# Second-layer edge sums kept node-major, with per-tile transposes before the closing matmul and the closing ScalarE work interleaved with them

A Trainium2 kernel in raw Bass, reviewed for correctness before it was run.

## The reference

~~~python
import numpy as np
import jax
import jax.numpy as jnp
def _softmax(x, axis=-1):
    return jax.nn.softmax(x, axis=axis)
def _gelu(x):
    return jax.nn.gelu(x, approximate=True)
def _silu(x):
    return jax.nn.silu(x)
def _sigmoid(x):
    return jax.nn.sigmoid(x)
def _layernorm(x, axis=-1, eps=1e-05):
    m = jnp.mean(x, axis=axis, keepdims=True)
    v = jnp.var(x, axis=axis, keepdims=True)
    return (x - m) / jnp.sqrt(v + eps)
def _scatter_add(tgt, idx, src, axis=0):
    return tgt.at[idx].add(src)
def _segment_sum(src, seg, n):
    return jax.ops.segment_sum(src, seg, n)
kernel_name = 'mk_gnn_resnorm_d2_gnn_r8_118ed0'
def setup_inputs(seed: int=0):
    np.random.seed(seed)
    _w = jnp.asarray
    def _rec_inputs():
        import jax
        import jax.numpy as jnp
        _gk = jax.random.key(seed)
        x = -0.0002117 + 1 * jax.random.normal(jax.random.fold_in(_gk, 1), (6250, 256), jnp.float32)
        _s = jax.random.randint(jax.random.fold_in(_gk, 2), (50000,), 0, 6250, jnp.int32)
        _d = jax.random.randint(jax.random.fold_in(_gk, 3), (50000,), 0, 6250, jnp.int32)
        _loop = jnp.arange(6250, dtype=jnp.int32)
        src = jnp.concatenate([_s, _d, _loop])
        dst = jnp.concatenate([_d, _s, _loop])
        _o = jnp.argsort(dst, stable=True)
        src = src[_o]
        dst = dst[_o]
        edge_weight = jax.random.uniform(jax.random.fold_in(_gk, 13), (106250,), jnp.float32, 0.0, 0.999998)
        edge_weight_n2 = jax.random.uniform(jax.random.fold_in(_gk, 14), (106250,), jnp.float32, 0.0, 0.999998)
        return (x, src, dst, edge_weight, edge_weight_n2)
    x, src, dst, edge_weight, edge_weight_n2 = _rec_inputs()
    def _L0_gnn_setup():
        import jax, jax.numpy as jnp
        import numpy as np
        N_NODES = 12500
        N_EDGES = 100000
        DIM = 256
        EPS = 1e-05
        key = jax.random.key(seed)
        ks = jax.random.split(key, 12)
        H = DIM
        s = 1.0 / np.sqrt(H)
        s2 = 1.0 / np.sqrt(2 * H)
        return {'feat': jax.random.normal(ks[0], (N_NODES, DIM), dtype=jnp.float32), 'src': jax.random.randint(ks[1], (N_EDGES,), 0, N_NODES, dtype=jnp.int32), 'dst': jax.random.randint(ks[2], (N_EDGES,), 0, N_NODES, dtype=jnp.int32), 'iw': jax.random.uniform(ks[3], (N_EDGES,), dtype=jnp.float32), 'ow': jax.random.uniform(ks[4], (N_EDGES,), dtype=jnp.float32), 'gamma': jnp.ones((DIM,), jnp.float32), 'beta': jnp.zeros((DIM,), jnp.float32), 'W_in': jax.random.uniform(ks[5], (H, H), jnp.float32, -s, s), 'b_in': jax.random.uniform(ks[6], (H,), jnp.float32, -s, s), 'W_out': jax.random.uniform(ks[7], (H, H), jnp.float32, -s, s), 'b_out': jax.random.uniform(ks[8], (H,), jnp.float32, -s, s), 'W_x2i': jax.random.uniform(ks[9], (2 * H, 2 * H), jnp.float32, -s2, s2), 'b_x2i': jax.random.uniform(ks[10], (2 * H,), jnp.float32, -s2, s2), 'W_h2h': jax.random.uniform(ks[11], (H, 2 * H), jnp.float32, -s, s)}
    _L0_gnn_all = _L0_gnn_setup()
    _L0_gnn_in = {k: v for k, v in _L0_gnn_all.items() if k in ('gamma', 'beta', 'W_in', 'b_in', 'W_out', 'b_out', 'W_x2i', 'b_x2i', 'W_h2h')}
    del _L0_gnn_all
    def _L1_gnn_setup():
        import jax, jax.numpy as jnp
        import numpy as np
        N = 12500
        E = 400000
        F_IN = 256
        F_OUT = 256
        def _spmm(edge_index, edge_weight, x, n):
            dst, src = (edge_index[0], edge_index[1])
            msg = edge_weight[:, None] * x[src]
            return jax.ops.segment_sum(msg, dst, num_segments=n)
        key = jax.random.key(seed)
        k1, k2, k3, k4, k5 = jax.random.split(key, 5)
        feature = jax.random.normal(k1, (N, F_IN), dtype=jnp.float32)
        edge_index = jax.random.randint(k2, (2, E), 0, N)
        edge_weight = jax.random.uniform(k3, (E,), dtype=jnp.float32)
        stdv = 1.0 / np.sqrt(F_OUT)
        weight = jax.random.uniform(k4, (F_IN, F_OUT), dtype=jnp.float32, minval=-stdv, maxval=stdv)
        bias = jax.random.uniform(k5, (F_OUT,), dtype=jnp.float32, minval=-stdv, maxval=stdv)
        return {'feature': feature, 'edge_weight': edge_weight, 'weight': weight, 'bias': bias, 'edge_index': edge_index, 'mode': 2}
    _L1_gnn_all = _L1_gnn_setup()
    _L1_gnn_in = {k: v for k, v in _L1_gnn_all.items() if k in ('weight', 'bias')}
    del _L1_gnn_all
    return {'x': x, 'src': src, 'dst': dst, 'edge_weight': edge_weight, 'edge_weight_n2': edge_weight_n2, 'L0_gnn_gamma': _L0_gnn_in['gamma'], 'L0_gnn_beta': _L0_gnn_in['beta'], 'L0_gnn_W_in': _L0_gnn_in['W_in'], 'L0_gnn_b_in': _L0_gnn_in['b_in'], 'L0_gnn_W_out': _L0_gnn_in['W_out'], 'L0_gnn_b_out': _L0_gnn_in['b_out'], 'L0_gnn_W_x2i': _L0_gnn_in['W_x2i'], 'L0_gnn_b_x2i': _L0_gnn_in['b_x2i'], 'L0_gnn_W_h2h': _L0_gnn_in['W_h2h'], 'L1_gnn_weight': _L1_gnn_in['weight'], 'L1_gnn_bias': _L1_gnn_in['bias']}
def reference(x, src, dst, edge_weight, edge_weight_n2, L0_gnn_gamma, L0_gnn_beta, L0_gnn_W_in, L0_gnn_b_in, L0_gnn_W_out, L0_gnn_b_out, L0_gnn_W_x2i, L0_gnn_b_x2i, L0_gnn_W_h2h, L1_gnn_weight, L1_gnn_bias):
    import jax
    import jax.numpy as jnp
    def _L0_gnn_ref(feat, src, dst, iw, ow, gamma, beta, W_in, b_in, W_out, b_out, W_x2i, b_x2i, W_h2h):
        import jax, jax.numpy as jnp
        import numpy as np
        N_NODES = 12500
        N_EDGES = 100000
        DIM = 256
        EPS = 1e-05
        N = feat.shape[0]
        num_steps = 1
        mean = jnp.mean(feat, axis=0)
        var = jnp.var(feat, axis=0)
        h = (feat - mean) * jax.lax.rsqrt(var + EPS) * gamma + beta
        for _ in range(num_steps):
            feat_in = h @ W_in + b_in
            feat_out = h @ W_out + b_out
            a_in = jax.ops.segment_sum(feat_in[src] * iw[:, None], dst, num_segments=N)
            a_out = jax.ops.segment_sum(feat_out[dst] * ow[:, None], src, num_segments=N)
            a = jnp.concatenate((a_in, a_out), axis=1)
            xi = a @ W_x2i + b_x2i
            hh = h @ W_h2h
            i_i, i_n = jnp.split(xi, 2, axis=1)
            h_i, h_n = jnp.split(hh, 2, axis=1)
            input_gate = jax.nn.sigmoid(i_i + h_i)
            new_gate = jnp.tanh(i_n + h_n)
            h = new_gate + input_gate * (h - new_gate)
        return h
    def _L1_gnn_ref(feature, edge_weight, weight, bias, edge_index, mode):
        import jax, jax.numpy as jnp
        import numpy as np
        N = 12500
        E = 400000
        F_IN = 256
        F_OUT = 256
        def _spmm(edge_index, edge_weight, x, n):
            dst, src = (edge_index[0], edge_index[1])
            msg = edge_weight[:, None] * x[src]
            return jax.ops.segment_sum(msg, dst, num_segments=n)
        if mode in (1, 2):
            feature = feature - jnp.mean(feature, axis=0, keepdims=True)
        if mode == 2:
            std = jnp.std(feature, axis=0, ddof=1) + 0.0001
            feature = feature / std
        support = _spmm(edge_index, edge_weight, feature, feature.shape[0])
        output = support @ weight
        return output + bias
    edge_index = jnp.stack([src, dst])
    x = _layernorm(x + _L0_gnn_ref(x, src, dst, edge_weight, edge_weight_n2, L0_gnn_gamma, L0_gnn_beta, L0_gnn_W_in, L0_gnn_b_in, L0_gnn_W_out, L0_gnn_b_out, L0_gnn_W_x2i, L0_gnn_b_x2i, L0_gnn_W_h2h), axis=-1)
    x = _layernorm(x + _L1_gnn_ref(x, edge_weight, L1_gnn_weight, L1_gnn_bias, edge_index, 2), axis=-1)
    return x
_drawn_inputs = setup_inputs
def setup_inputs(seed=0):
    import zlib
    import numpy as np
    out = dict(_drawn_inputs(seed))
    spreads = {'L0_gnn_gamma': (1.0, 0.2), 'L0_gnn_beta': (0.0, 0.1)}
    factors = {'L0_gnn_b_x2i': 8.0}
    for name, (base, spread) in spreads.items():
        noise = np.random.default_rng([zlib.crc32(name.encode()), seed]).standard_normal(out[name].shape)
        drawn = base * np.exp(spread * noise) if base else spread * noise
        out[name] = jnp.asarray(drawn.astype(out[name].dtype))
    for name, factor in factors.items():
        out[name] = (out[name] * factor).astype(out[name].dtype)
    return out
~~~

## The kernel before

This version passed the check below.

Parts that the change does not touch are left out, as marked.

~~~python
import concourse.bass as bass
import concourse.mybir as mybir
from contextlib import ExitStack
P = 128
N, D, E = 6250, 256, 106250
NT = -(-N // P)
NTP = NT + 1
FULL = N // P
TAIL = N - FULL * P
CPG = 4
GE = CPG * P
NG = -(-(E // GE + NT) // 8) * 8
NG_PLAIN = -(-(-(-E // GE)) // 8) * 8
NC = NG * CPG
NM = NG_PLAIN * CPG
NX = NC - NM
UR = 256
NU = E // UR + NT
RW = 4
SUMS = 258
MW = 260
MROWS = NU * UR + NG * GE - E
SPAN = 6
SPANS = FULL // SPAN
FIRST = 20
GATES = 3
RING = 4
LAST_ROWS = 11
LAST_HOTS = 6
LAST_SUMS = 3
NCH = -(-(E // P + NT) // (4 * CPG)) * 4 * CPG
DEST_BITS = 10
FIRST_END = E // P
EPS = 1e-5
F32 = mybir.dt.float32
I32 = mybir.dt.int32
ALU = mybir.AluOpType
ACT = mybir.ActivationFunctionType
AX = mybir.AxisListType
# ... lines 40 to 60 left out
def gnn_program(nc, x, src, dst, edge_weight, edge_weight_n2, gamma, beta, w_in, b_in, w_out, b_out,
                w_x2i, b_x2i, w_h2h, w_l1, b_l1, out):
    ctx = ExitStack()
    with ctx:
        def sb(name, shape, dt=F32):
            return ctx.enter_context(nc.sbuf_tensor(name, shape, dt))
        def dram(name, shape, dt=F32):
            return nc.dram_tensor(name, shape, dt, kind="Internal").ap()
        class Semaphores(dict):
            def __missing__(self, name):
                self[name] = ctx.enter_context(nc.semaphore(name))
                return self[name]
        S = Semaphores()
# ... lines 74 to 79 left out
        gate_rows = dram("gate_rows", [NT * P, 3 * D])
        node_a = sb("node_a", [P, NTP, D])
        node_c = sb("node_c", [P, NTP, MW])
        X_AT = RING * CPG * MW + 2 * NC
        work = sb("work", [P, X_AT + 4160])
        def area(at, shape, dt=F32):
            n = 1
            for d in shape:
# ... lines 88 to 91 left out
            elif len(shape) == 3:
                v = v.rearrange("p (a b c) -> p a b c", b=shape[1], c=shape[2])
            return v if dt == F32 else v.bitcast(dt)
        flat_c = node_c[:, :, :].rearrange("p t d -> p (t d)")
        def part_c(k, n=1):
# ... lines 97 to 109 left out
        slot, src_id = slot_f.bitcast(I32), src_f.bitcast(I32)
        raw_si, raw_di = area(0, [NC], I32), area(NC, [NC], I32)
        raw_place = slot_f
        raw = [area(2 * NC, [NC]), half_unit, area(X_AT - 2 * NC, [NC]), area(X_AT - NC, [NC])]
        carried = columns[:, 4 * D + 3 * NC:4 * D + 7 * NC].rearrange("p (c k) -> p c k", k=RW)
        back = columns[:, 0:4 * NU].rearrange("p (c k) -> p c k", k=2)
        wx = sb("wx", [P, 4, 2 * D])
        wh = sb("wh", [P, 2, 2 * D])
        back_id = wh[:, :, :].rearrange("p k n -> p (k n)").bitcast(I32)[:, 0:2 * NU]
        w1 = sb("w1", [P, 2, D])
        gamma_b, beta_b, b1_b = sb("gamma_b", [P, D]), sb("beta_b", [P, D]), sb("b1_b", [P, D])
        bias_b = sb("bias_b", [P, 4 * D])
# ... lines 122 to 124 left out
        dev = sb("dev", [P, 2])
        ident, ones, upper = sb("ident", [P, P]), sb("ones", [P, P]), sb("upper", [P, P])
        iota = sb("iota", [P, P])
        iota_w = sb("iota_w", [P, NTP])
# ... lines 129 to 153 left out
        bn6, mv, rstd = sb("bn6", [P, 2, 6]), sb("mv", [P, 4, 2]), sb("rstd", [P, 4, 1])
        mv_all, rstd_all = kept[:, 0:2 * NT].rearrange("p (t k) -> p t k", k=2), kept[:, 2 * NT:3 * NT]
        big = area(0, [RING, CPG, MW])
        hot_at = RING * CPG * MW
        hot = area(hot_at, [2, CPG, P])
        hot_b = [area(hot_at + 1024 + k * GE, [CPG, P]) for k in range(2)] + [v.rearrange("p (a b) -> p a b", b=P) for v in (bio_b, bx_b)]
        hot_w = area(hot_at + 1024, [2, CPG, P])
        hot_ahead = area(hot_at + 4928, [GE])
        tab = area(hot_at + 2048, [2, D])
        place_b = area(hot_at + 2560, [2, GE])
        extra = hot_at + 3584
        cx, cg, ct = (area(extra + a, [n]) for a, n in ((0, D), (D, 3 * D), (4 * D, D)))
        pair = area(hot_at + 2048, [RING, 4, MW])
        gates_in = columns[:, 8 * D:8 * D + GATES * 4 * D].rearrange("p (k n) -> p k n", k=GATES)
        ub, gb = area(2048, [2, 2 * D]), area(3072, [2, 2 * D])
        st = area(hot_at, [2, 4, P])
        node_rows = area(hot_at + 2048, [2, D])
        result = wx[:, :, :].rearrange("p k (u d) -> p (k u) d", d=D)
        xn, hn = area(hot_at + 1024, [2, D]), area(hot_at + 1536, [2, D])
        shifted = area(hot_at + 1024, [2, 2 * D])
        mean_t = area(hot_at + 2048, [2, P])
        last_hot = [hot[:, k, :, :] for k in range(2)] + [area(hot_at + 2304 + k * GE, [CPG, P]) for k in range(LAST_HOTS - 2)]
        last_rows = [big[:, k, :, 0:D] for k in range(RING)] + [area(hot_at + 2304 + (LAST_HOTS - 2) * GE, [CPG, D])] + [
            columns[:, 4 * NU + k * CPG * D:4 * NU + (k + 1) * CPG * D].rearrange("p (j d) -> p j d", d=D)
            for k in range(LAST_ROWS - RING - 1)]
        xs, xt = area(X_AT, [RING, 2 * D]), area(X_AT + 3904, [D])
        shift_t, bio_t, w_t = area(X_AT + 2048, [2, P]), area(X_AT + 2304, [4, P]), area(X_AT + 2880, [8, P])
        const_row = xs[0:1, 2:4, :]
        in_sums = node_a[:, :, :].rearrange("p t d -> p (t d)").rearrange("p (k n) -> p k n", k=2)
        low_tiles = NTP // 2
        in_w_row = flat_c[0:1, low_tiles * MW:low_tiles * MW + NTP * P]
        in_w = sb("in_w", [P, NT])
        neg_mean = in_w
        const_b = area(0, [2, 2 * D])
        def hot_flat(h):
            return hot[:, h, :, :].rearrange("p a b -> p (a b)")
        def halves(v):
            return v.rearrange("p (k n) -> p k n", k=2)
        def bank(name, n=1):
            return ctx.enter_context(nc.psum_tensor(name, [P, n * 2 * D], F32))
        banks23, banks67 = bank("ps23", 2), bank("ps67", 2)
        ps = [bank("ps0"), bank("ps1")] + [banks23[:, k * 2 * D:(k + 1) * 2 * D] for k in range(2)] + [bank("ps4"), bank("ps5")]
        ps += [banks67[:, k * 2 * D:(k + 1) * 2 * D] for k in range(2)]
# ... lines 197 to 204 left out
        PLAIN, ALL = NG_PLAIN // RING, NG // RING
        PAIRS = NU // 2
        def pairs_of(g):
            done = [(n * PAIRS + RING * (PLAIN - FIRST) - 1) // (RING * (PLAIN - FIRST)) for n in (g - RING * FIRST, g + 1 - RING * FIRST)]
            return list(range(max(done[0], 0), min(done[1], PAIRS)))
        PACKED = NTP // 2
        LOW_BITS, WIN_BITS = 13, 6
        RANKED = 14
        CLEARED = 2 * NTP // 5
        BASES_T = 5
        LAST = NCH // CPG
        LAST_TURNS = LAST // RING
        LOADS_W = 11 * 16
        STATS = FULL // 2 + 1
        SUMMED = FULL // (2 * RING)
        SQUARED = SUMMED + 1 + FULL // 4
        SHIFTS = SQUARED + 5
        XPAIRS = FULL // 2
        X_SHIFT = 1 + XPAIRS // RING
        PREP = RANKED
        BATCHES = -(-NT // RING)
        def final_sum(t):
            return ps[6 + t // 2 % 2][:, t % 2 * D:(t % 2 + 1) * D]
        def whole_by(t):
            return (FIRST_END + t) // CPG
        def finals_of(g, lag):
            return [t for t in range(NT) if min(whole_by(t) + lag, LAST) == g]
        def batch(b):
            return range(b * RING, min((b + 1) * RING, NT))
        block = ctx.enter_context(nc.Block())
        @block.sync
        def _(sp):
            sp.wait_ge(S["pads_set"], 1)
            full2 = (E - P * GE) // GE
            even = full2 // 16 * 16
            for a, to, loaded in edges:
                v = to.rearrange("p (h q) -> p h q", h=2)
                rows = a[0:(P + full2) * GE].rearrange("(g q) -> g q", q=GE)
                sp.dma_start(v[:, 0, :], rows[0:P, :]).then_inc(S[loaded], 16)
                sp.dma_start(v[0:even, 1, :], rows[P:P + even, :]).then_inc(S[loaded], 16)
            sp.wait_ge(S["flagged"], 1)
            general = nc.sync.value_load(flag[0:1, 0:1], min_val=0, max_val=1)
            with sp.If(general):
                sp.wait_ge(S["re_empty"], 1)
                for g in range(NG // 16):
                    sp.dma_start(records[g * 16 * GE:(g + 1) * 16 * GE, :].rearrange("(p q) k -> p (q k)", p=P),
                                 rec[:, 0:16 * GE // P, :].rearrange("p q k -> p (q k)")).then_inc(S["re_cleared"], 16)
                sp.wait_ge(S["re_put"], 16 * NC)
                rv = records.rearrange("(h g q) k -> h g (q k)", h=2, q=GE)
                for hh in range(2):
                    sp.dma_start(reload[:, hh, :, :].rearrange("p q k -> p (q k)"), rv[hh]).then_inc(S["re_loaded"], 16)
# ... lines 256 to 271 left out
            for q in range(XPAIRS):
                need(sp, S["x_used"], XPAIRS - RING + q + 1 if q < RING else 0)
                need(sp, S["x_sq_used"], q - RING + 1)
                x_load(q, q % RING)
# ... lines 276 to 362 left out
            for b in range(BATCHES):
# ... lines 364 to 368 left out
                else:
                    for lo, hi in ((0, TAIL // 16 * 16), (TAIL // 16 * 16, TAIL)):
                        sp.dma_start(out[t * P + lo:t * P + hi, :], result[lo:hi, r, :]).then_inc(S[f"result_stored{b % 2}"], 16)
            sp.wait_ge(S["result_stored0"], 16 * (BATCHES // 2 + 2))
            sp.wait_ge(S["result_stored1"], 16 * (BATCHES // 2))
            sp.wait_ge(S["zero_rows"], 16 * NTP)
        @block.gpsimd
# ... lines 376 to 473 left out
        def _(act):
# ... lines 475 to 485 left out
            nc.scalar.activation(node_a[:, CLEARED:NTP, :], zeros[:, :, 0:D].broadcast_to([P, NTP - CLEARED, D]),
                                 ACT.Copy).then_inc(S["sums_cleared"], 1)
            act.wait_ge(S["weight_loaded"], 16 * 8)
            for d, s in ((wio[:, :, 0:D], w_in.rearrange("(k p) n -> p k n", p=P)),
# ... lines 490 to 515 left out
            for n in range(4):
                act.wait_ge(S["weights_turned"], n + 1)
                to = carried[:, n % 2 * NC // 2:(n % 2 + 1) * NC // 2, 1 - n // 2]
                nc.scalar.activation(to.rearrange("p (g j) -> p g j", j=CPG), ps[4 + n % 2][:, :].rearrange("p (j g) -> p g j", j=CPG),
                                     ACT.Copy).then_inc(S["weights_copied"], 1)
            act.wait_ge(S["weights_copied"], 4)
            for i in range(X_SHIFT):
# ... lines 523 to 533 left out
            def weights_turned():
                act.wait_ge(S["prep_mm"], 1)
                nc.scalar.activation(w_t[:, 0:4, :], ps[3][:, :].rearrange("p (k n) -> p k n", k=4), ACT.Copy)
                nc.scalar.activation(w_t[:, 4:8, :], ps[0][:, :].rearrange("p (k n) -> p k n", k=4), ACT.Copy).then_inc(S["prep_out"], 1)
            def biases_turned():
                act.wait_ge(S["prep_mm"], 2)
                nc.scalar.activation(bio_t, ps[1][:, :].rearrange("p (k n) -> p k n", k=4), ACT.Copy).then_inc(S["prep_out"], 1)
            def constants():
                act.wait_ge(S["prep_mm"], 3)
# ... lines 543 to 564 left out
            def out_turn(i, tiles, first=False):
                for s in range(RING):
                    if not (first and s < 2):
                        out_messages(i, s)
                    if s == 0 and tiles:
                        act.wait_ge(S["c_turned"], i + 1)
                        need(act, S["c_mm"], i)
                        nc.scalar.activation(ct, ps[6][:, 0:D], ACT.Copy).then_inc(S["c_out"], 1)
            act.wait_ge(S["slots_ready"], 1)
            for s in range(2):
# ... lines 575 to 584 left out
            def keep(q, k, n):
# ... lines 586 to 589 left out
                for u in range(2):
                    need(act, S["back_kept"], 2 * q + u)
                    nc.scalar.activation(back_id[:, bass.ds(to[u], 2)], pair[:, k, 2 * u:2 * u + 2, D + 3], ACT.Copy)
                    nc.scalar.activation(back[:, bass.ds(to[u], 2), :], pair[:, k, 2 * u:2 * u + 2, D + 1:D + 3],
                                         ACT.Copy).then_inc(S["back_kept"], 1)
            act.wait_ge(S["back_load0"], 16)
            nc.scalar.activation(back_id[:, 2 * NU - NT:2 * NU], zeros[:, 0, 0:NT], ACT.Copy)
            nc.scalar.activation(back[:, 2 * NU - NT:2 * NU, :].rearrange("p c k -> p (c k)"), zeros[:, 0, 0:2 * NT],
                                 ACT.Copy).then_inc(S["back_cleared"], 1)
            act.wait_ge(S["back_cleared"], 1)
            for g in range(RING * FIRST, NG_PLAIN):
# ... lines 601 to 608 left out
            def gates_step(t, s):
                r = 1 - s
                if is_tile(t):
                    need(act, S["e_turned"], t - 1)
                    act.sem_inc(S["may"], 1)
                    nc.scalar.activation(node_rows[:, s, :], tile_of(node_c, t), ACT.Copy).then_inc(S["e_rows"], 1)
                if is_tile(t - 1):
                    need(act, S["e_mm"], t - 2)
                    nc.scalar.activation(st[:, r, 0:2, :], in_sums[:, :, bass.ds((t - 1) * P, P)], ACT.Copy)
                    act.wait_ge(S["e_turned"], t)
                    nc.scalar.activation(st[:, r, 2:4, :], halves(ps[r][:, 0:D]), ACT.Copy).then_inc(S["e_out"], 1)
                if is_tile(t - 3):
                    act.wait_ge(S["gate_sums"], t - 2)
# ... lines 622 to 624 left out
                    nc.scalar.activation(gb[:, r, D:2 * D], ub[:, r, D:2 * D], ACT.Tanh).then_inc(S["gates_made"], 1)
                    nc.scalar.activation(in_sums[:, :, bass.ds((t - 3) * P, P)], halves(zeros[:, 0, 0:D]), ACT.Copy).then_inc(S["in_cleared"], 1)
            def deviation(k, n=SPAN):
                act.wait_ge(S["y_stats"], k + 1)
# ... lines 629 to 642 left out
            deviation(SPANS - 1, SPAN + 1)
            def square_pair(k, s, p=P, n=2):
                act.wait_ge(S["x1_shifted"], k + 1)
                nc.scalar.activation(shifted[0:p, s, 0:n * D], shifted[0:p, s, 0:n * D], ACT.Square).then_inc(S["x1_sq"], 1)
            for i in range(0, FULL // 4):
                for s in range(2):
                    square_pair(2 * i + s, s)
            square_pair(FULL // 2, 0, TAIL, 1)
            act.wait_ge(S["d_var"], 1)
            nc.scalar.activation(scale_b[:, :], scale_b[:, :], ACT.Sqrt).then_inc(S["d_var"], 1)
            def last_deviation(b):
                act.wait_ge(S["e_mv"], NT + batch(b)[-1] + 1)
                ts = slice(batch(b)[0], batch(b)[-1] + 1)
                nc.scalar.activation(rstd_all[:, ts], mv_all[:, ts, 1], ACT.Sqrt, bias=eps_c[:, :]).then_inc(S["l_dev"], 1)
            def last_normalise(b):
                act.wait_ge(S["l_rstd"], b + 1)
                need(act, S[f"result_stored{b % 2}"], b // 2 * 16)
                for t in batch(b):
                    last = nc.scalar.activation(result[:, t % (2 * RING), :], node_c[:, t, 0:D], ACT.Identity,
                                                bias=neg_mean[:, t:t + 1], scale=rstd_all[:, t:t + 1])
                last.then_inc(S["result"], 1)
            for b in range(BATCHES):
                last_deviation(b)
                last_normalise(b)
        @block.tensor
        def _(pe):
            pe.wait_ge(S["constants"], 5)
            pe.wait_ge(S["widest"], 1)
            nc.tensor.matmul(ps[6][:, 0:1], ones[:, :], widest[:, :], start=True, stop=True).then_inc(S["widest"], 1)
            def place_sums(ready, done):
                pe.wait_ge(ready, 1)
                nc.tensor.matmul(ps[6][:, 0:NTP], upper[:, :], cnt[:, :], start=True, stop=True)
                nc.tensor.matmul(ps[6][:, P:P + NTP], ones[:, :], cnt[:, :], start=True, stop=True).then_inc(done, 1)
            pe.wait_ge(S["flagged"], 1)
            general = nc.tensor.value_load(flag[0:1, 0:1], min_val=0, max_val=1)
            pe.wait_ge(S["weight_loaded"], 16 * 8)
            def by_chunk(v):
                return v.rearrange("p (h j q) -> p h j q", h=2, j=CPG)
            with pe.If(general):
                for n in range(8):
                    if n:
                        pe.wait_ge(S["re_copied"], n)
                    for j in range(CPG):
                        last = nc.tensor.transpose(ps[6][:, j * P:(j + 1) * P], by_chunk(raw[n // 2])[:, n % 2, j, :], ident[:, :])
                    last.then_inc(S["re_turned"], 1)
                place_sums(S["re_counted"], S["re_sums"])
                pe.wait_ge(S["re_copied"], 9)
                for j in range(CPG):
                    last = nc.tensor.transpose(ps[6][:, j * P:(j + 1) * P], by_chunk(raw[0])[:, 1, j, :], ident[:, :])
                last.then_inc(S["re_turned"], 1)
            pe.wait_ge(S["edges_final"], 1)
            def turn(to, v, half, turned):
                for j in range(CPG):
                    last = nc.tensor.transpose(to[:, j * P:(j + 1) * P], by_chunk(v)[:, half, j, :], ident[:, :])
                last.then_inc(turned, 1)
            for n in range(2):
                turn(ps[6 + n], raw[0], n, S["columns_turned"])
# ... lines 700 to 757 left out
            def turn_affine():
                pe.wait_ge(S["x_var"], 3)
                for k in range(2):
                    nc.tensor.transpose(ps[0][:, k * P:(k + 1) * P], scale_b[:, k * P:(k + 1) * P], ident[:, :])
                for k in range(2):
                    last = nc.tensor.transpose(ps[0][:, (2 + k) * P:(3 + k) * P], mean_b[:, k * P:(k + 1) * P], ident[:, :])
# ... lines 764 to 802 left out
            def out_mm(g, h, hots=None):
                pe.wait_ge(S["out_hot"], g + 1)
                need(pe, S["out_msg"], g - 1)
                hots = hot_flat(h) if hots is None else hots
                for j in range(CPG):
                    b = ps[2 * h + j // 2]
# ... lines 809 to 811 left out
            def out_turn(i, tiles, first=False):
                for s in range(RING):
# ... lines 814 to 825 left out
                    if s == 0 and tiles:
                        pe.wait_ge(S["cx_loaded"], (i + 1) * 16)
                        need(pe, S["c_out"], i)
                        for k in range(2):
                            last = nc.tensor.transpose(ps[6][:, k * P:(k + 1) * P], cx[:, k * P:(k + 1) * P], ident[:, :])
                        last.then_inc(S["c_turned"], 1)
                    if s == 1 and tiles:
# ... lines 833 to 867 left out
            def gates_step(t, s):
                if is_tile(t):
                    pe.wait_ge(S["e_rows"], t + 1)
                    need(pe, S["e_out"], t - 1)
                    for k in range(2):
                        last = nc.tensor.transpose(ps[s % 2][:, k * P:(k + 1) * P], node_rows[:, s % 2, k * P:(k + 1) * P], ident[:, :])
                    last.then_inc(S["e_turned"], 1)
                if is_tile(t - 1):
                    r, b = 1 - s % 2, 2 + (s - 1) % 3
                    pe.wait_ge(S["e_out"], t)
                    need(pe, S["gate_sums"], t - 3)
                    for k in range(4):
                        last = nc.tensor.matmul(ps[b][:, :], st[:, r, k, :], wx[:, k, :], start=k == 0, stop=k == 3)
                    last.then_inc(S["e_mm"], 1)
            over_tiles(pe, gates_step, 1, turn=SPAN)
            def x1_sums(i, s):
                pe.wait_ge(S["x1_made"], NT)
                t = 2 * (RING * i + s)
                nc.tensor.matmul(ps[6][:, :], ones[:, :], node_c[:, t:t + 2, 0:D], start=t == 0, stop=False)
            def last_x1_sum():
                nc.tensor.matmul(ps[6][:, 0:D], ones[0:TAIL, :], node_c[0:TAIL, FULL, 0:D], start=False, stop=True).then_inc(S["x1_sum"], 1)
            def pair_sum(k, s, first=False):
                pe.wait_ge(S["x1_sq"], k + 1)
                nc.tensor.matmul(ps[7][:, :], ones[:, :], shifted[:, s, :], start=first, stop=False).then_inc(S["x1_sq_used"], 1)
            def last_pair_sum(k, s):
                pe.wait_ge(S["x1_sq"], k + 1)
                nc.tensor.matmul(ps[7][:, 0:D], ones[0:TAIL, :], shifted[0:TAIL, s, 0:D], start=False, stop=True).then_inc(S["x1_sq_used"], 1)
            def second_turn(i, after=None):
                for s in range(RING):
                    g = RING * i + s
                    k, h = g % LAST_ROWS, g % LAST_HOTS
                    pe.wait_ge(S[f"second_rows{k}"], (g // LAST_ROWS + 1) * 16 * CPG)
                    pe.wait_ge(S["second_hot"], g + 1)
                    need(pe, S["second_added"], g - LAST_SUMS + 1)
                    for j in range(CPG):
                        for d in range(2):
                            last = nc.tensor.matmul(ps[2 * (g % LAST_SUMS) + j // 2][:, (2 * (j % 2) + d) * P:(2 * (j % 2) + d + 1) * P],
                                                    last_rows[k][:, j, d * P:(d + 1) * P], last_hot[h][:, j, :], start=True, stop=True)
                    last.then_inc(S["second_mm"], 1)
                    if after:
                        after(i, s)
            for i in range(SUMMED):
                second_turn(i, x1_sums)
            last_x1_sum()
            second_turn(SUMMED)
            def pairs(i, s):
                if s % 2:
                    pair_sum(2 * (i - SUMMED - 1) + s // 2, s // 2, first=isinstance(i, int) and i == SUMMED + 1 and s == 1)
            second_turn(SUMMED + 1, pairs)
            for i in range(SUMMED + 2, SQUARED):
                second_turn(i, pairs)
            second_turn(SQUARED)
            last_pair_sum(STATS - 1, 0)
            second_turn(SQUARED + 1)
            second_turn(SQUARED + 2)
            pe.wait_ge(S["d_var"], 3)
            for k in range(2):
                nc.tensor.transpose(ps[6][:, k * P:(k + 1) * P], mean_b[:, k * P:(k + 1) * P], ident[:, :])
                last = nc.tensor.transpose(ps[7][:, k * P:(k + 1) * P], scale_b[:, k * P:(k + 1) * P], ident[:, :])
            last.then_inc(S["d_turned"], 1)
            second_turn(SQUARED + 3)
            pe.wait_ge(S["w1_scaled"], 1)
            for k in range(2):
                last = nc.tensor.matmul(ps[7][:, 0:D], mean_t[:, k, :], w1[:, k, :], start=k == 0, stop=k == 1)
            last.then_inc(S["shift_mm"], 1)
            def final(t):
                pe.wait_ge(S["second_added"], whole_by(t) + 1)
                if t >= 4 and t % 2 == 0:
                    pe.wait_ge(S["e_y"], NT + t - 2)
                for k in range(2):
                    last = nc.tensor.matmul(final_sum(t), node_a[:, t, k * P:(k + 1) * P], w1[:, k, :], start=k == 0, stop=k == 1)
                last.then_inc(S["e_mm"], 1)
            def finals(i, s):
                for t in finals_of(RING * i + s, 2):
                    final(t)
            for i in range(SQUARED + 4, LAST_TURNS):
                second_turn(i, finals)
            for t in finals_of(LAST, 2):
                final(t)
        @block.vector
        def _(dve):
            link = Chain(dve, S["dve_chain"])
            V = nc.vector
            V.memset(raw_si[:, GE:2 * GE], NT * P)
            V.memset(raw_di[:, GE:2 * GE], N - 1)
            V.memset(raw[2][:, GE:2 * GE], 0.0)
            V.memset(raw[3][:, GE:2 * GE], 0.0)
            link(V.memset(xs[0:1, 0, 0:1], 0.0))
            dve.sem_inc(S["pads_set"], 1)
            V.memset(rest_cnt[:, :], 0.0)
            link(V.memset(rest_code, 0.0))
            V.memset(node_a[:, 0:CLEARED, :], 0.0).then_inc(S["sums_cleared"], 1)
            dve.wait_ge(S["ends_loaded"], 16 * 8)
            link(V.tensor_copy(raw[1], raw_di))
            def mean_of(to, sums, n=N):
                link(V.tensor_scalar(to[:, :], sums[:, 0:D], 1.0 / n, None, ALU.mult))
                link(V.scalar_tensor_tensor(to[:, :], sums[:, D:2 * D], 1.0 / n, to[:, :], ALU.mult, ALU.add))
            def by_half(v):
                return v.rearrange("p (h q) -> p h q", h=2)
            def low_high():
                V.tensor_reduce(dlow[:, :], by_half(raw[1]), AX.X, ALU.min)
                link(V.tensor_reduce(dhigh[:, :], by_half(raw[1]), AX.X, ALU.max))
            low_high()
            link(V.tensor_tensor(wide[:, :], dhigh[:, :], dlow[:, :], ALU.subtract))
            link(V.tensor_scalar(wide[:, :], wide[:, :], float(P - 1), None, ALU.is_gt))
            V.tensor_reduce(widest[:, :], wide[:, :], AX.X, ALU.max).then_inc(S["widest"], 1)
            link(V.tensor_copy(raw[0], raw_si))
            dve.wait_ge(S["widest"], 2)
# ... lines 976 to 978 left out
            with dve.If(general):
# ... lines 980 to 1001 left out
                with dve.Fori(0, NTP) as w:
                    chain = Chain(dve, S["re_count"], w * 4)
                    chain(V.tensor_scalar(mask, win, iota_w[:, bass.ds(w, 1)], None, ALU.is_equal))
                    chain(V.tensor_tensor_scan(scan, mask, mask, 0.0, ALU.add, ALU.max))
                    V.tensor_copy(cnt[:, bass.ds(w, 1)], scan[:, NC - 1:NC])
                    chain(V.tensor_tensor(mask, scan, mask, ALU.mult))
# ... lines 1008 to 1012 left out
                sub(V.tensor_scalar(alig[:, :], aligi[:, :], float(GE), None, ALU.add))
                sub(V.tensor_tensor_scan(ends[:, :], alig[:, :], alig[:, :], 0.0, ALU.add, ALU.max))
                sub(V.tensor_tensor(starts[:, :], ends[:, :], alig[:, :], ALU.subtract))
                sub(V.scalar_tensor_tensor(basew[:, :], starts[:, :], -1.0, ps[6][:, 0:NTP], ALU.add, ALU.add))
# ... lines 1017 to 1032 left out
                sub(last)
                sub(V.tensor_reduce(dhigh[:, :], by_half(raw[1]), AX.X, ALU.max))
                sub(V.tensor_scalar(dhigh[:, :], dhigh[:, :], 0.0, None, ALU.max))
                sub(V.tensor_copy(dwini[:, :], dhigh[:, :]))
                sub(V.tensor_scalar(dwini[:, :], dwini[:, :], ~(P - 1), None, ALU.bitwise_and))
                sub(V.tensor_copy(dhigh[:, :], dwini[:, :]))
                for hh in range(2):
                    v = raw[1][:, hh * GE:(hh + 1) * GE]
                    last = V.tensor_scalar(v, v, dhigh[:, hh:hh + 1], None, ALU.max)
                sub(last)
                dve.sem_inc(S["re_copied"], 1)
# ... lines 1044 to 1157 left out
            def add_in(g, s, low):
                dve.wait_ge(S["in_mm"], g + 1)
                need(dve, S["in_added"], g)
                o = in_sums[:, :, bass.ds(low, P)]
                V.tensor_tensor(o, o, halves(ps[4 + s % 2][:, 0:D]), ALU.add).then_inc(S["in_added"], 1)
            def in_turn(i, beside=(), first=False, last=False, between=None, numbers=numbers_in):
                for s in range(RING):
# ... lines 1165 to 1228 left out
            RANKS_X = 3 * (X_SHIFT - 1)
# ... lines 1230 to 1340 left out
            def out_hots(i, s, numbers=numbers_out, hots=None):
# ... lines 1342 to 1346 left out
                else:
                    V.tensor_scalar(hot_flat(h) if hots is None else hots, place_b[:, h, :], pcol[:, :], None, ALU.is_equal).then_inc(S["out_hot"], 1)
                need(dve, S[f"sent{s}"], i * 16 * CPG)
                carry = V.tensor_copy(big[:, s, :, D:D + RW], carried[:, bass.ds(g * CPG, CPG), :])
# ... lines 1351 to 1486 left out
            def gates_step(t, s):
                r = 1 - s
                if is_tile(t - 1):
                    chain = Chain(dve, S["u_chain"], 2 * (t - 1))
                    dve.wait_ge(S["e_mm"], t)
                    need(dve, S["gates_made"], t - 2)
                    dve.sem_inc(S["may"], 1)
# ... lines 1494 to 1585 left out
            def scale_weights():
                dve.wait_ge(S["d_turned"], 1)
                V.tensor_scalar(mean_t, halves(ps[6][:, 0:D]), -1.0, None, ALU.mult)
                link(V.tensor_copy(dev[:, :], ps[7][:, 0:D].rearrange("p (k n) -> p k n", k=2)[:, :, 0]))
                for k in range(2):
                    last = V.tensor_scalar(w1[:, k, :], w1[:, k, :], dev[:, k:k + 1], None, ALU.mult)
                link(last)
                dve.sem_inc(S["w1_scaled"], 1)
# ... lines 1594 to 1596 left out
            def add_shift(t, n):
                bias = b1_b[:, :].rearrange("p (o d) -> p o d", o=1).broadcast_to([P, n, D])
                o = node_c[:, bass.ds(t, n), 0:D]
                V.tensor_tensor(o, o, bias, ALU.add).then_inc(S["x1_biased"], 1)
                dve.wait_ge(S["x1_biased"], 3 * (t // 2 if isinstance(t, int) else now[0] - SHIFTS) + 1)
                for u in range(n):
                    o = tile_of(node_c, t + u)
                    V.scalar_tensor_tensor(o, mean_b[:, :], node_c[:, bass.ds(t + u, 1), D + 1], o, ALU.mult, ALU.add).then_inc(S["x1_biased"], 1)
            def last_scale(b):
                ts = slice(batch(b)[0], batch(b)[-1] + 1)
                dve.wait_ge(S["l_dev"], b + 1)
                link(V.reciprocal(rstd_all[:, ts], rstd_all[:, ts]))
                V.scalar_tensor_tensor(neg_mean[:, ts], mv_all[:, ts, 0], -1.0, rstd_all[:, ts], ALU.mult, ALU.mult).then_inc(S["l_rstd"], 1)
            def final_add(t):
                dve.wait_ge(S["e_mm"], NT + min(t // 2 * 2 + 2, NT))
                V.tensor_tensor(node_c[:, t, 0:D], node_c[:, t, 0:D], final_sum(t), ALU.add).then_inc(S["e_y"], 1)
            def final_stats(t):
                dve.wait_ge(S["e_y"], NT + t + 1)
                dve.wait_ge(S["e_mv"], NT + t - 1)
                V.bn_stats(bn6[:, t % 2, :], node_c[:, t, 0:D]).then_inc(S["e_bn"], 1)
            def final_mean_var(t):
                dve.wait_ge(S["e_bn"], NT + t + 1)
                dve.sem_inc(S["may"], 1)
                V.bn_aggr(mv_all[:, t, :], bn6[:, t % 2, :]).then_inc(S["e_mv"], 1)
            def scales_of(g):
                return [b for b in range(BATCHES) if batch(b)[-1] in finals_of(g - 1, 3)]
            def hot_second(g, j):
                if j == 0:
                    need(dve, S["second_mm"], g - LAST_HOTS + 1)
                hot_j = V.tensor_scalar(last_hot[g % LAST_HOTS][:, j, :], iota[:, :], back[:, g * CPG + j:g * CPG + j + 1, 1],
                                        back[:, g * CPG + j:g * CPG + j + 1, 0], ALU.is_equal, ALU.mult)
                if j == CPG - 1:
                    hot_j.then_inc(S["second_hot"], 1)
            def add_second(g, j, w):
                need(dve, S["second_adds"], g * CPG + j)
                V.tensor_tensor(tile_of(node_a, w), tile_of(node_a, w),
                                ps[2 * (g % LAST_SUMS) + j // 2][:, (j % 2) * D:(j % 2 + 1) * D], ALU.add).then_inc(S["second_adds"], 1)
            def second_turn(i):
                for g in range(RING * i, RING * (i + 1)):
                    ts = finals_of(g, 3)
                    for t in ts:
                        final_add(t)
                    wins = windows(g, range(CPG), chunk_wins)
                    dve.wait_ge(S["second_mm"], g + 1)
                    for j in range(CPG):
                        add_second(g, j, wins[j])
                        if j < len(ts):
                            final_stats(ts[j])
                        if g + LAST_HOTS - 1 < LAST:
                            hot_second(g + LAST_HOTS - 1, j)
                        if j < len(ts):
                            final_mean_var(ts[j])
                    dve.wait_ge(S["second_adds"], (g + 1) * CPG)
                    dve.sem_inc(S["second_added"], 1)
                    for b in scales_of(g):
                        last_scale(b)
            dve.wait_ge(S["back_kept"], 2 * PAIRS)
            for g in range(LAST_HOTS - 1):
# ... lines 1655 to 1685 left out
            for i in range(SHIFTS + FULL // 2, LAST_TURNS):
                second_turn(i)
            at_end = finals_of(LAST, 3)
            for n, t in enumerate(at_end):
                final_add(t)
# ... lines 1691 to 1694 left out
                if n == 1:
                    for b in scales_of(LAST):
                        last_scale(b)
            final_stats(NT - 1)
            final_mean_var(NT - 2)
            final_mean_var(NT - 1)
            for b in range(BATCHES):
                if batch(b)[-1] in at_end:
                    last_scale(b)
_INS = ["x", "src", "dst", "edge_weight", "edge_weight_n2", "L0_gnn_gamma", "L0_gnn_beta", "L0_gnn_W_in",
        "L0_gnn_b_in", "L0_gnn_W_out", "L0_gnn_b_out", "L0_gnn_W_x2i", "L0_gnn_b_x2i", "L0_gnn_W_h2h",
        "L1_gnn_weight", "L1_gnn_bias"]
def kernel(**inputs):
# ... lines 1708 to 1713 left out
    for name in _INS:
        a = _np.ascontiguousarray(inputs[name])
        arrays[f"in_{name}"] = a
        args.append(nc.dram_tensor(f"in_{name}", a.shape, _mybir.dt.from_np(a.dtype), kind="ExternalInput").ap())
    args.append(nc.dram_tensor("out_0", (N, D), _mybir.dt.float32, kind="ExternalOutput").ap())
# ... lines 1719 to 1722 left out
~~~

## The change

The second aggregation now multiplies with the one-hot as the stationary operand and a whole 256-wide row block as the moving one. Each chunk then takes one matmul instead of two, and `node_a` holds sums as nodes by features. A finished tile is transposed by TensorE into banks 4 and 5, copied by ScalarE into the four-slot buffer `turned`, and used from there for the product with `w1`. To free those two banks, group sums rotate over two bank pairs instead of three from group `TURNED_FROM` on. ScalarE interleaves the transposed copies with the closing layer-norm batches so that the tail overlaps.

~~~diff
--- before.py
+++ after.py
@@ -171,8 +171,9 @@
         result = wx[:, :, :].rearrange("p k (u d) -> p (k u) d", d=D)
         xn, hn = area(hot_at + 1024, [2, D]), area(hot_at + 1536, [2, D])
         shifted = area(hot_at + 1024, [2, 2 * D])
         mean_t = area(hot_at + 2048, [2, P])
+        turned = area(hot_at + 1024, [4, 2, P])
         last_hot = [hot[:, k, :, :] for k in range(2)] + [area(hot_at + 2304 + k * GE, [CPG, P]) for k in range(LAST_HOTS - 2)]
         last_rows = [big[:, k, :, 0:D] for k in range(RING)] + [area(hot_at + 2304 + (LAST_HOTS - 2) * GE, [CPG, D])] + [
             columns[:, 4 * NU + k * CPG * D:4 * NU + (k + 1) * CPG * D].rearrange("p (j d) -> p j d", d=D)
             for k in range(LAST_ROWS - RING - 1)]
@@ -222,16 +223,23 @@
         XPAIRS = FULL // 2
         X_SHIFT = 1 + XPAIRS // RING
         PREP = RANKED
         BATCHES = -(-NT // RING)
+        TURNED_FROM = FIRST_END // CPG // LAST_SUMS * LAST_SUMS - LAST_SUMS
         def final_sum(t):
             return ps[6 + t // 2 % 2][:, t % 2 * D:(t % 2 + 1) * D]
         def whole_by(t):
             return (FIRST_END + t) // CPG
+        def sums_banks(g):
+            return 2 * (g % LAST_SUMS if g < TURNED_FROM else (g - TURNED_FROM) % (LAST_SUMS - 1))
+        def summed_before(g):
+            return max([n for n in range(max(g - 2 * LAST_SUMS, 0), g) if sums_banks(n) == sums_banks(g)], default=-1) + 1
         def finals_of(g, lag):
             return [t for t in range(NT) if min(whole_by(t) + lag, LAST) == g]
         def batch(b):
             return range(b * RING, min((b + 1) * RING, NT))
+        def scales_of(g):
+            return [b for b in range(BATCHES) if batch(b)[-1] in finals_of(g - 1, 3)]
         block = ctx.enter_context(nc.Block())
         @block.sync
         def _(sp):
             sp.wait_ge(S["pads_set"], 1)
@@ -660,9 +668,22 @@
                 for t in batch(b):
                     last = nc.scalar.activation(result[:, t % (2 * RING), :], node_c[:, t, 0:D], ACT.Identity,
                                                 bias=neg_mean[:, t:t + 1], scale=rstd_all[:, t:t + 1])
                 last.then_inc(S["result"], 1)
-            for b in range(BATCHES):
+            def turned_out(t):
+                act.wait_ge(S["e_turned"], NT + t + 1)
+                if t >= 4:
+                    act.wait_ge(S["e_mm"], NT + t - 3)
+                nc.scalar.activation(turned[:, t % 4, :, :], halves(ps[4 + t % 2][:, 0:D]), ACT.Copy).then_inc(S["e_out"], 1)
+            ready = 0
+            for g in range(TURNED_FROM, LAST + 1):
+                for t in finals_of(g, 2):
+                    turned_out(t)
+                for b in scales_of(g):
+                    last_deviation(b)
+                    last_normalise(b)
+                    ready = b + 1
+            for b in range(ready, BATCHES):
                 last_deviation(b)
                 last_normalise(b)
         @block.tensor
         def _(pe):
@@ -897,13 +918,12 @@
                     g = RING * i + s
                     k, h = g % LAST_ROWS, g % LAST_HOTS
                     pe.wait_ge(S[f"second_rows{k}"], (g // LAST_ROWS + 1) * 16 * CPG)
                     pe.wait_ge(S["second_hot"], g + 1)
-                    need(pe, S["second_added"], g - LAST_SUMS + 1)
+                    need(pe, S["second_added"], summed_before(g))
                     for j in range(CPG):
-                        for d in range(2):
-                            last = nc.tensor.matmul(ps[2 * (g % LAST_SUMS) + j // 2][:, (2 * (j % 2) + d) * P:(2 * (j % 2) + d + 1) * P],
-                                                    last_rows[k][:, j, d * P:(d + 1) * P], last_hot[h][:, j, :], start=True, stop=True)
+                        last = nc.tensor.matmul(ps[sums_banks(g) + j // 2][:, (j % 2) * D:(j % 2 + 1) * D],
+                                                last_hot[h][:, j, :], last_rows[k][:, j, :], start=True, stop=True)
                     last.then_inc(S["second_mm"], 1)
                     if after:
                         after(i, s)
             for i in range(SUMMED):
@@ -929,22 +949,35 @@
             pe.wait_ge(S["w1_scaled"], 1)
             for k in range(2):
                 last = nc.tensor.matmul(ps[7][:, 0:D], mean_t[:, k, :], w1[:, k, :], start=k == 0, stop=k == 1)
             last.then_inc(S["shift_mm"], 1)
+            def turn_final(t):
+                pe.wait_ge(S["second_added"], max(whole_by(t) + 1, TURNED_FROM))
+                if t >= 2:
+                    pe.wait_ge(S["e_out"], NT + t - 1)
+                for k in range(2):
+                    last = nc.tensor.transpose(ps[4 + t % 2][:, k * P:(k + 1) * P], node_a[:, t, k * P:(k + 1) * P], ident[:, :])
+                last.then_inc(S["e_turned"], 1)
             def final(t):
-                pe.wait_ge(S["second_added"], whole_by(t) + 1)
+                pe.wait_ge(S["e_out"], NT + t + 1)
                 if t >= 4 and t % 2 == 0:
                     pe.wait_ge(S["e_y"], NT + t - 2)
                 for k in range(2):
-                    last = nc.tensor.matmul(final_sum(t), node_a[:, t, k * P:(k + 1) * P], w1[:, k, :], start=k == 0, stop=k == 1)
+                    last = nc.tensor.matmul(final_sum(t), turned[:, t % 4, k, :], w1[:, k, :], start=k == 0, stop=k == 1)
                 last.then_inc(S["e_mm"], 1)
+            def finals_at(g):
+                ts = finals_of(g, 2)
+                for n, t in enumerate(ts):
+                    turn_final(t)
+                    if n:
+                        final(t - 1)
+                if ts:
+                    final(ts[-1])
             def finals(i, s):
-                for t in finals_of(RING * i + s, 2):
-                    final(t)
+                finals_at(RING * i + s)
             for i in range(SQUARED + 4, LAST_TURNS):
                 second_turn(i, finals)
-            for t in finals_of(LAST, 2):
-                final(t)
+            finals_at(LAST)
         @block.vector
         def _(dve):
             link = Chain(dve, S["dve_chain"])
             V = nc.vector
@@ -1617,10 +1650,8 @@
             def final_mean_var(t):
                 dve.wait_ge(S["e_bn"], NT + t + 1)
                 dve.sem_inc(S["may"], 1)
                 V.bn_aggr(mv_all[:, t, :], bn6[:, t % 2, :]).then_inc(S["e_mv"], 1)
-            def scales_of(g):
-                return [b for b in range(BATCHES) if batch(b)[-1] in finals_of(g - 1, 3)]
             def hot_second(g, j):
                 if j == 0:
                     need(dve, S["second_mm"], g - LAST_HOTS + 1)
                 hot_j = V.tensor_scalar(last_hot[g % LAST_HOTS][:, j, :], iota[:, :], back[:, g * CPG + j:g * CPG + j + 1, 1],
@@ -1629,9 +1660,9 @@
                     hot_j.then_inc(S["second_hot"], 1)
             def add_second(g, j, w):
                 need(dve, S["second_adds"], g * CPG + j)
                 V.tensor_tensor(tile_of(node_a, w), tile_of(node_a, w),
-                                ps[2 * (g % LAST_SUMS) + j // 2][:, (j % 2) * D:(j % 2 + 1) * D], ALU.add).then_inc(S["second_adds"], 1)
+                                ps[sums_banks(g) + j // 2][:, (j % 2) * D:(j % 2 + 1) * D], ALU.add).then_inc(S["second_adds"], 1)
             def second_turn(i):
                 for g in range(RING * i, RING * (i + 1)):
                     ts = finals_of(g, 3)
                     for t in ts:
~~~

## The check

The check is the build for the chip, then a run in the instruction-level simulator with its race detector on. The run must end, and the outputs must be finite and agree with the reference within bounds. The ways it can end:

A. it passes
B. a data race: two accesses to the same memory (SBUF, PSUM or DRAM) that nothing orders, a PSUM bank conflict among them
C. a semaphore race: a wait that different increments can meet, or an increment or clear that is not ordered with a wait and can change what the wait sees
D. deadlock or hang: instructions wait on each other for ever, whether the build finds the cycle, the simulator stops, or the run times out
E. NaN or inf turns up in an output or on the way
F. wrong values: finite, but they differ from the reference by more than the check allows
G. a read of memory that was never written or still holds another tile's data, or an access out of bounds
H. the build refuses the kernel: no space, an operand or instruction that the hardware rules do not allow, or a check of the builder such as low-precision accumulation
I. the chip stops the program with an error

## The review, before the run

**Numbers.** NT = 49, E // P = 830, NCH = 880, LAST = 220, LAST_TURNS = 55, BATCHES = 13, TURNED_FROM = 204. `whole_by(t)` = (830 + t) // 4, so it is 207 for t = 0 and 219 for t = 48.

**Layout: safe.** The matmul with `last_hot[h][:, j, :]` stationary and `last_rows[k][:, j, :]` moving gives [node, 256]. Four chunks fill two banks, and `add_second` reads the same slices. `turn_final` restores [feature, node] for `w1`, whose per-feature scaling is unchanged.

**Sum banks: safe.** Below 204, `summed_before(g)` equals the old g − 2. Group 204 waits for 202 (group 201 added), 205 for 203, 206 for 205, 207 for 206. Each bank pair is drained before it is rewritten.

**Banks 4 and 5: safe.** Group 203 was their last sum user, and `turn_final` waits for `second_added` of at least 208. Reuse by t − 2 is held by `e_out >= NT + t - 1`. The PSUM page forbids two engines in one bank and quadrant at once; these waits keep PE and ScalarE apart.

**`turned`: safe.** It covers hot_at + 1024 to hot_at + 2048, the old `shifted`, and ends before `mean_t` and `last_hot[2]`. The last `shifted` read precedes the first `e_turned` of this phase in PE order. Slot reuse waits for `e_mm >= NT + t - 3`, which is `final(t-4)`.

**Semaphore bases: safe as shown.** The visible gate phase leaves `e_turned`, `e_out` and `e_mm` at NT each. Each has one incrementing engine here.

**Steady groups, order across engines.** At g = 212, ScalarE does `turned_out(10..13)`, then `last_deviation(0)`, then waits for `l_rstd`. DVE runs `final_add(6..9)` at the head of group 212 and calls `last_scale(0)` only at its end. PE's `final(10)` and `final(12)` need adds 7 and 9, which are already made. This pattern is live through g = 219.

**The tail, g = 220.** This is the place that deserves the least trust.

- `finals_of(220, 2)` is t = 42..48, seven tiles rather than four.
- `finals_of(220, 3)`, `at_end` on DVE, is t = 38..48.
- `scales_of(220)` is [8], because tile 35 lies in `finals_of(219, 3)` = 34..37.

ScalarE runs all seven `turned_out` calls before `last_deviation(8)`.

DVE runs `final_add(38)`, `final_add(39)`, then at `if n == 1` calls `last_scale(8)`. That executes `dve.wait_ge(S["l_dev"], b + 1)`, which needs 9. Batches 0..7 have given only 8. `final_add(40)` and `final_add(41)` come after this wait.

PE in `finals_at(220)` issues turn 42, turn 43, final 42, turn 44, final 43, turn 45, final 44, turn 46 and so on. `final(42)` needs `e_y` = NT + 40, which add 39 gives. `final(44)` executes `pe.wait_ge(S["e_y"], NT + t - 2)`, NT + 42, which needs `final_add(41)`.

The three engines then stand as follows:

- PE waits in `final(44)` for `e_y` NT + 42, with `e_y` at NT + 40.
- DVE waits in `last_scale(8)` for `l_dev` 9, with `l_dev` at 8.
- ScalarE waits in `turned_out(46)` for `e_turned` NT + 47, with `e_turned` at NT + 46, because turn 46 stands behind `final(44)`.

Nothing else increments these semaphores at this point, so the cycle is closed. In the earlier version ScalarE reached `last_deviation(8)` without waiting on PE's late tiles, so the same DVE order was harmless. Lines 1691 to 1694 are hidden. They most likely hold the lagged stats and mean/variance calls, and they cannot move add 41 before the `n == 1` branch in a plain loop.

**Numerics and build.** These are fp32 throughout, with 256 output columns inside one bank and transposes of the kind already used. Nothing there looks doubtful.

Chances: A 4%, B 3%, C 1%, D 89%, E 0.5%, F 1%, G 0.5%, H 1%, I 0%.

Forecast: D

## The result

The version deadlocked.

~~~text
DeadlockException: Deadlock detected!
simulate(): machine quiescent with 16 timeline(s) still parked — deadlock:
  core 0 I-25237: parked on SemWait { wait: SyncWait { sync_type: semaphore, id: 195, ant_name: Some("e_turned"), wait_mode: sem_ge_imm, wait_value: Some(96), wait_reg: None }, receive_overhead_ns: 4 }
  core 0 I-34546: parked on DeviceAcquire { device: Engine { engine: PE, component: WAIT_STAGE }, role: OTHER, parts: DeviceParts { mask: 65535, mode: 0 } }
  core 0 I-34546: parked on SemWait { wait: SyncWait { sync_type: semaphore, id: 168, ant_name: Some("e_y"), wait_mode: sem_ge_imm, wait_value: Some(91), wait_reg: None }, receive_overhead_ns: 29 }
  core 0 I-34547: parked on DeviceAcquire { device: Engine { engine: PE, component: WAIT_STAGE }, role: OTHER, parts: DeviceParts { mask: 65535, mode: 0 } }
  core 0 I-34549: parked on DeviceAcquire { device: Engine { engine: PE, component: WAIT_STAGE }, role: OTHER, parts: DeviceParts { mask: 65535, mode: 0 } }
  core 0 I-5073: parked on SemWait { wait: SyncWait { sync_type: semaphore, id: 152, ant_name: Some("result"), wait_mode: sem_ge_imm, wait_value: Some(9), wait_reg: None }, receive_overhead_ns: 0 }
  core 0 I-63302: parked on SemWait { wait: SyncWait { sync_type: semaphore, id: 206, ant_name: Some("l_dev"), wait_mode: sem_ge_imm, wait_value: Some(9), wait_reg: None }, receive_overhead_ns: 7 }
  core 0 I-63304: parked on DeviceAcquire { device: Engine { engine: DVE, component: WAIT_STAGE }, role: OTHER, parts: DeviceParts { mask: 65535, mode: 0 } }
  core 0 I-63306: parked on DeviceAcquire { device: Engine { engine: DVE, component: WAIT_STAGE }, role: OTHER, parts: DeviceParts { mask: 65535, mode: 0 } }
  core 0 I-63308: parked on DeviceAcquire { device: Engine { engine: DVE, component: WAIT_STAGE }, role: OTHER, parts: DeviceParts { mask: 65535, mode: 0 } }
  core 0 I-63416: parked on SemWait { wait: SyncWait { sync_type: semaphore, id: 96, ant_name: Some("barrier_Pool_Activation_PE_DVE_SP_gather"), wait_mode: sem_ge_imm, wait_value: Some(4), wait_reg: None }, receive_overhead_ns: 8 }
  Core 0: ACT waits for PE, PE waits for DVE, DVE waits for ACT.
  The program has branches, so an instruction said to be still to come may never run.
  Core 0: ACT is stuck at I-25237 (EventSemaphore, just before kernel.py:676): e_turned (Sem195) is 95 and must be >= 96. PE I-34551 (Matmult, kernel.py:958) would add 1, but comes 4 instructions after I-34546, where PE is stuck; 2 more instructions would add to it.
[cut]
~~~

## The repair

A later version passed the same check. Against the failing version:

~~~diff
--- before.py
+++ after.py
@@ -670,22 +670,23 @@
                                                 bias=neg_mean[:, t:t + 1], scale=rstd_all[:, t:t + 1])
                 last.then_inc(S["result"], 1)
             def turned_out(t):
                 act.wait_ge(S["e_turned"], NT + t + 1)
                 if t >= 4:
                     act.wait_ge(S["e_mm"], NT + t - 3)
                 nc.scalar.activation(turned[:, t % 4, :, :], halves(ps[4 + t % 2][:, 0:D]), ACT.Copy).then_inc(S["e_out"], 1)
             ready = 0
             for g in range(TURNED_FROM, LAST + 1):
+                for b in scales_of(g):
+                    last_deviation(b)
                 for t in finals_of(g, 2):
                     turned_out(t)
                 for b in scales_of(g):
-                    last_deviation(b)
                     last_normalise(b)
                     ready = b + 1
             for b in range(ready, BATCHES):
                 last_deviation(b)
                 last_normalise(b)
         @block.tensor
         def _(pe):
             pe.wait_ge(S["constants"], 5)
             pe.wait_ge(S["widest"], 1)
~~~

## Which parts matter

Each of these was run through the same check:

- only the part of the repair at lines 679 to 679 (from `for t in finals_of(g, 2):`) of the failing version: failed with a data race ("RaceCondition: Single-core race (core 0) / READ(kept) without proper synchronization with prior op WRITE(kept) which is Activation instruction #3042, but this READ is only synchronized with Activation instructions through #3037. / Prior Instruction I-25081 : ACT Activation wait:S[e_mv]>=53 out=[dt.float32@kept_set+98:[[192, 128], [1, 4]]] in=[dt.float32@kept_set+1:[[192, 128], [2, 4]], dt.float32@eps_c_set:[[1, 128], [1, 1]], 1, 0] func=ActivationFunctionType.Sqrt  update:S[l_dev]++1")
- only the part of the repair at lines 682 to 682 (from `last_deviation(b)`) of the failing version: deadlocked, as before

## Why

**The lines.** In the failing version, each ScalarE trip first runs `for t in finals_of(g, 2): turned_out(t)` and only then `last_deviation(b)` for `scales_of(g)`. The last trip, g = 220, is where this order closes a cycle.

**What the last trip holds.** NT is 49 and `whole_by(t)` is (830 + t) // 4.
- `finals_of(220, 2)` is tiles 42 to 48, seven instead of the usual four.
- `scales_of(220)` is batch 8, whose last tile is 35.
- On VectorE, `at_end` starts at tile 38. `if n == 1:` therefore calls `last_scale(8)` after `final_add(39)` and before `final_add(40)`.

**Each engine in code order.**
- PE's `finals_at(220)` issues turn 42, turn 43, final 42, turn 44, final 43, turn 45, final 44, turn 46. `final(44)` waits for `e_y` of at least NT + 44 - 2 = 91, which needs `final_add(41)`.
- VectorE stands in `last_scale(8)`, ahead of adds 40 and 41. It waits for `l_dev` 9, and batches 0 to 7 have given 8.
- ScalarE would give that ninth increment in `last_deviation(8)`, but this stands behind all seven `turned_out` calls. `turned_out(46)` waits for `e_turned` 49 + 46 + 1 = 96. Turn 46 stands behind `final(44)`, so the count is 95.

These are the three printed waits: `e_turned` 96, `e_y` 91 and `l_dev` 9. The tool states the same ring: "ACT waits for PE, PE waits for DVE, DVE waits for ACT." The wait on `result` 9 is downstream, since batch 8 is never normalised.

**Why earlier trips run.** There VectorE makes the group's `final_add` calls at its head and calls `last_scale` at its end. The adds PE needs are already made when VectorE waits for `l_dev`.

**The repair.** It moves `last_deviation(b)` ahead of the `turned_out` loop and leaves `last_normalise(b)` after it. `last_deviation(8)` waits only for `e_mv` 49 + 35 + 1 = 85, which VectorE gives during group 219. `l_dev` can then reach 9 without tile 46, `last_scale(8)` passes, adds 40 and 41 follow, and PE goes on. One edge of the ring is gone, so this is a cure.

**The parts.** Neither half stands alone.
- With only the insertion, each deviation in the loop runs twice. The run failed on a write at `e_mv>=53`, which is batch 0, with the read ordered only through Activation #3037 and not #3042. The gap fits g = 212: first Sqrt, four copies for tiles 10 to 13, second Sqrt. VectorE's reciprocal is the likely reader, passing on the first `l_dev`; the message does not name it.
- With only the removal, the loop gives no `l_dev` at all, and `ready` skips those batches afterwards. By the code, VectorE then stops at `last_scale(0)` while ScalarE waits for `l_rstd`. The run deadlocked, but its message is not printed, so this place is inferred.

**Not involved.** The new operand order of the sums matmul, `sums_banks`, `summed_before` and the layout of `turned` are unchanged by the repair. Moving `last_scale(8)` on VectorE past the later adds might also break the ring; not run.

## On a chip

It would hang on a chip as well: three instruction streams wait on semaphore counts that none of them can reach. This rests on the code and on the Trainium skill's "Debugging Trainium Hangs", which lists an unsatisfiable set of semaphore waits among the causes of a kernel hang.

## The review in hindsight

The forecast was right, and the tool's three waits are those the review gave: `turned_out(46)`, `final(44)` and `last_scale(8)`. The deciding step was to treat the tail apart from the steady groups: "`finals_of(220, 2)` is t = 42..48, seven tiles rather than four". That was followed by listing each engine's own order through g = 220.

The review had first shown the same ScalarE order to be safe while VectorE's adds stand at the head of the group. It then noticed that in the tail `if n == 1` puts `last_scale(8)` before add 41. It also said correctly why the earlier version tolerated that unchanged VectorE order. The hidden lines 1691 to 1694 were named and rightly judged unable to alter the result. The run shows no flaw in the argument.

## What to carry to other kernels

When work is interleaved on one engine's in-order stream, every wait added early can also delay each semaphore increment placed after it. List who waits for those increments and what they still owe the first engine.
Check the last trip on its own numbers: clamped schedules such as `min(whole_by(t) + lag, LAST)` pile more items there, and the consumer may run a different order from its steady loop.
Consider issuing the short step that other engines wait for before a long series of waits on those engines, and check that its own waits and operands do not need that series. When it moves, move it whole, since here the added copy alone raced and the removal alone deadlocked.
